# A change to a kernel

A Trainium2 kernel in raw Bass. Each change is traced through the code before it is run; then its result is given, and at the end why.

## The inputs

From the reference program:

~~~python
kernel_name = 'mk_early_fusion_d1_tok_img1024_r4_171921'
~~~

The reference program's inputs, by name, type and shape:

~~~text
x: float32 [16, 3, 112, 112]
txt: float32 [16, 77, 256]
L0_tok_W: float32 [256, 768]
L0_tok_b: float32 [256]
L0_attn_W_attn: float32 [3072, 256]
L0_attn_b_attn: float32 [3072]
L0_attn_W_proj: float32 [256, 1024]
L0_attn_b_proj: float32 [256]
L0_ffn_in_proj_w: float32 [4, 768, 256]
L0_ffn_in_proj_b: float32 [4, 768]
L0_ffn_out_proj_w: float32 [4, 256, 256]
L0_ffn_out_proj_b: float32 [4, 256]
L0_ffn_ln1_w: float32 [4, 256]
L0_ffn_ln1_b: float32 [4, 256]
L0_ffn_lin1_w: float32 [4, 1024, 256]
L0_ffn_lin1_b: float32 [4, 1024]
L0_ffn_lin2_w: float32 [4, 256, 1024]
L0_ffn_lin2_b: float32 [4, 256]
L0_ffn_ln2_w: float32 [4, 256]
L0_ffn_ln2_b: float32 [4, 256]
L0_ffn_gate_w: float32 [4, 256]
L0_ffn_gate_b: float32 [4]
~~~

## The kernel

This version passes the check below. Parts that the changes do not touch are left out, as marked.

~~~python
from contextlib import ExitStack
import concourse.bass as bass
from concourse import mybir
F32 = mybir.dt.float32
F32R = mybir.dt.float32r
U32 = mybir.dt.uint32
ALU = mybir.AluOpType
ACT = mybir.ActivationFunctionType
AX_X = mybir.AxisListType.X
B = 16
T = 126
NI = 49
D = 256
KD = D // 128
NP = 6
H = 16
G = 4
J = H // G
HD = 64
KY = H * HD // 128
ED = D // H
E = 4
K = 2
SLOTS = B * K
DFF = 1024
KF = DFF // 128
# ... lines 27 to 32 stand in the diff
C_ID = 0
C_E16 = C_ID + 128
C_HEAD = C_E16 + B * K
NC = C_HEAD + 2
# ... lines 37 to 42 left out
class Turn:
    def __init__(self, pair, c):
        self.pair, self.c, self.par = pair, c, c % 2
    def n(self, per=1, j=0):
        return self.pair * (2 * per) + (per * self.c + j)
    def halves(self, per, j):
        return self.pair * per + (per * (self.c // 2) + j)
    def back(self, k):
        return Turn(self.pair, self.c - k)
    def first(self):
        return isinstance(self.pair, int) and self.c == 0
def at_least(eng, sem, value):
    if isinstance(value, int) and value <= 0:
        return
    eng.wait_ge(sem, value)
def apart(eng):
    eng.nop(nofuse=True)
class Chain:
    def __init__(self, eng, sem, turn, per):
        self.eng, self.sem, self.turn, self.per, self.j = eng, sem, turn, per, 0
    def __call__(self, ins):
        self.j += 1
        assert self.j <= self.per
        ins.then_inc(self.sem, 1)
        self.eng.wait_ge(self.sem, self.turn.n(self.per, self.j))
        apart(self.eng)
    def end(self):
        assert self.j == self.per, self.j
# ... lines 71 to 77 left out
def pipeline(eng, step, n, depth=3):
    def stages(t):
        return [0 <= t - k < n for k in range(depth)]
    first = depth + 1 + (n - depth - 1) % 2
    for t in range(first):
        step(Turn(0, t), stages(t))
    with eng.Fori(0, (n - first) // 2) as pair:
        for k in range(2):
            step(Turn(pair, first + k), [True] * depth)
    for t in range(n, n + depth - 1):
        step(Turn(0, t), stages(t))
def early_fusion_layer(nc, patches, txt, consts, masks_in, w_tok, b_tok, w_qkv, b_qk, b_v, w_proj, b_proj,
                       w_qk, w_v, w_out, w_l1, w_l2, b_qk_e, b_l1, vec_a, vec_b, gate_w, gate_b, out):
    top = ExitStack()
    with top:
        def sem(name):
            return top.enter_context(nc.semaphore(name))
        def sb(name, shape, dt=F32, ctx=top):
# ... lines 96 to 102 stand in the diff
        va = sb("va", [T, E, NVA])
# ... lines 104 to 109 stand in the diff
        loaded_masks = sem("loaded_masks")
# ... lines 111 to 114 left out
        loaded_bv = sem("loaded_bv")
# ... lines 116 to 121 stand in the diff
                return sb("attn_" + name, shape, dt, ph)
            masks = s1("masks", [T, NM])
            wtok = s1("wtok", [128, NP, D])
            wqkv = s1("wqkv", [128, KD, 3 * H * HD])
# ... lines 126 to 142 left out
            rstd = s1("rstd", [T, 1])
            st2 = s1("st2", [T, 6])
            mv2 = s1("mv2", [T, 2])
            ve2 = s1("ve2", [T, 1])
            zT = s1("zT", [128, KD, T])
            zT_h = s1("zT_h", [128, KD, T], F32R)
            zT_l = s1("zT_l", [128, KD, T], F32R)
            qT = [s1(f"qT{i}", [128, H // 2, T]) for i in range(2)]
            kT = [s1(f"kT{i}", [128, H // 2, T]) for i in range(2)]
            V = [s1(f"V{i}", [T, H, HD + 1]) for i in range(2)]
# ... lines 153 to 159 left out
            att = s1("att", [T, G, J, T])
            nm = s1("nm", [T, G, J])
# ... lines 162 to 167 stand in the diff
            wval_high, wval_low = sem("wval_high"), sem("wval_low")
# ... lines 169 to 173 left out
            set_up, bqs_set, ch_h2 = sem("set_up"), sem("bqs_set"), sem("ch_h2")
# ... lines 175 to 178 left out
            PT_copied, yT_copied = sem("PT_copied"), sem("yT_copied")
# ... lines 180 to 188 stand in the diff
                    def load(a, first=False):
                        if not first:
                            sp.wait_ge(tok_done, a.n(1, -1))
                        sp.dma_start(patch[a.par][:, :, :], patches[a.n()]).then_inc(in_patch[a.par], 16)
                        if not first:
                            sp.wait_ge(hb_done, a.n(1, -1))
                            sp.wait_ge(z_done, a.n(1, -1))
                        sp.dma_start(h[a.par][NI:T, :], txt[a.n()]).then_inc(in_txt[a.par], 16)
                    def load_w(part):
                        cols = slice(part * H * HD, (part + 1) * H * HD)
                        sp.dma_start(wqkv[:, :, cols], w_qkv[:, :, cols]).then_inc(loaded_wqkv[part], 16)
                    load(Turn(0, 0), True)
                    sp.dma_start(wtok[:, :, :], w_tok).then_inc(loaded_tok, 16)
# ... lines 202 to 205 left out
                    sp.dma_start(wproj[:, :, :], w_proj).then_inc(loaded_proj, 16)
# ... lines 207 to 210 left out
                def _(pe):
                    mm = nc.tensor.matmul
# ... lines 213 to 257 left out
                    def scores(c, half):
                        if half == 0:
                            pe.wait_ge(q_copied, c.n(2, 2))
# ... lines 261 to 266 stand in the diff
                                last = mm(heads_ps[half * 2 + q][0:T, j * T:(j + 1) * T], qT[c.par][rows, chunk, :],
                                          kT[c.par][rows, chunk, :], start=True, stop=True)
                                if j == J - 1:
# ... lines 270 to 275 left out
                    def weigh_v(c, g):
                        pe.wait_ge(PT_copied, c.n(4, g + 1))
                        if g == 0:
                            pe.wait_ge(v_copied, c.n(2, 2))
                        for j in range(J):
                            head = g // 2 * 8 + 2 * j + g % 2
# ... lines 282 to 287 stand in the diff
                            c8 = f * 4 + j
                            last = nc.tensor.transpose(heads_ps[2 * f][:, j * T:(j + 1) * T],
                                                       y[:, 2 * c8:2 * c8 + 2, :].rearrange("p a d -> p (a d)"), idT)
                        last.then_inc(yT_done, 1)
                    def project(c, f):
                        pe.wait_ge(yT_low, c.n(2, f + 1))
                        for c8 in range(f * 4, f * 4 + 4):
                            last = three_passes(nc.tensor, x0[0:T, 0:D], (yT_h[:, c8, :], yT_l[:, c8, :]),
                                                (wproj_h[:, c8, :], wproj_l[:, c8, :]), c8 == 0, c8 == KY - 1)
# ... lines 297 to 303 stand in the diff
                            qk_fill(m, 0)
# ... lines 305 to 316 left out
                        if on[1]:
# ... lines 318 to 320 left out
                            mm(x1[0:T, 0:T], masks[:, M_UP:M_UP + T], relu0[:, :],
                               start=True, stop=True).then_inc(ff_done, 1)
                        if on[2]:
                            weigh_v(c, 0)
                            weigh_v(c, 1)
                        if on[0]:
                            tokens(a)
                        if on[2]:
                            transpose_p(c, 2)
                            transpose_p(c, 3)
                        if on[1]:
                            v_fill(m, 0)
# ... lines 333 to 338 stand in the diff
                        if on[2]:
# ... lines 340 to 348 left out
                        if on[0]:
# ... lines 350 to 363 stand in the diff
                        low_part(v, wtok_l[:, k:k + 2, :], wtok[:, k:k + 2, :], wtok_h[:, k:k + 2, :]).then_inc(wtok_low, 1)
                    dve.wait_ge(loaded_btok, 16)
                    def biased_scores(c, g):
# ... lines 367 to 371 left out
                        v.tensor_tensor(att[:, g, :, :], heads_ps[g][0:T, 0:J * T].rearrange("p (j k) -> p j k", j=J),
                                        bm[c.par][:, :].unsqueeze(1).to_broadcast([T, J, T]), ALU.add).then_inc(ch_c, 1)
# ... lines 374 to 388 left out
                    def outputs_of_heads(c, g):
# ... lines 390 to 393 left out
                        v.reciprocal(rden[:, g, :].unsqueeze(2), got[:, :, HD:HD + 1]).then_inc(ch_c, 1)
                        dve.wait_ge(ch_c, c.n(8, 4 + g + 1))
                        yv = y[:, :, :].rearrange("p (f j q) d -> p f q j d", f=2, q=2)
                        v.tensor_tensor(yv[:, g // 2, g % 2, :, :], got[:, :, 0:HD],
                                        rden[:, g, :].unsqueeze(2).to_broadcast([T, J, HD]),
                                        ALU.mult).then_inc(y_done, 1)
                    def tokens_and_stats(a):
                        link = Chain(dve, ch_a, a, 1)
                        dve.wait_ge(tok_done, a.n(1, 1))
                        at_least(dve, hb_done, a.n(1, -1))
                        v.tensor_tensor(h[a.par][0:NI, :], x0[0:NI, 0:D], btok[:, :], ALU.add).then_inc(h_done, 1)
# ... lines 405 to 415 left out
                    def norm(a):
                        dve.wait_ge(stats_done, a.n(1, 1))
                        dve.wait_ge(rstd_done, a.n(1, 1))
                        at_least(dve, zT_done, a.n())
                        v.tensor_scalar(z[:, :], h[a.par][:, :], mv[:, 0:1], rstd[:, 0:1],
                                        ALU.subtract, ALU.mult).then_inc(z_done, 1)
                    def step(t, on):
                        a, m, c, d = t, t.back(1), t.back(2), t.back(3)
                        link = Chain(dve, ch_t, m, 16)
                        def take(rounds):
                            for r in rounds:
                                src = order if r == 0 else left
                                link(v.max(eight[:, :], src[:, :]))
                                link(v.match_replace(left[:, :], eight[:, :], src[:, :], TAKEN))
                        if on[2]:
                            biased_scores(c, 0)
                            biased_scores(c, 1)
# ... lines 433 to 439 stand in the diff
                            apart(dve)
                            v.bn_stats(st2[:, :], hc).then_inc(ch_h2, 1)
                            dve.wait_ge(ch_h2, d.n(2, 2))
                            apart(dve)
                            v.bn_aggr(mv2[:, :], st2[:, :]).then_inc(h2_done, 1)
# ... lines 445 to 451 left out
                        if on[1]:
# ... lines 453 to 456 left out
                            v.scalar_tensor_tensor(out=relu0[:, :], in0=x1[0:T, 0:T], scalar=0.0,
                                                   in1=masks[:, M_KEEP:M_KEEP + T], op0=ALU.max,
                                                   op1=ALU.mult).then_inc(relu_done, 1)
                            copy_k(m, 1)
                            dve.wait_ge(ff_done, m.n(1, 1))
                            link(v.scalar_tensor_tensor(out=order[:, 0:T], in0=x1[0:T, 0:T], scalar=-1.0,
                                                        in1=masks[:, M_ORDER:M_ORDER + T], op0=ALU.mult, op1=ALU.add))
# ... lines 464 to 466 left out
                        if on[1]:
                            take((0, 1))
# ... lines 469 to 480 stand in the diff
                        if on[2]:
# ... lines 482 to 488 stand in the diff
                            copy_v(m, 1)
                            take((5, 6))
                            link(v.scalar_tensor_tensor(out=kept[:, :], in0=left[:, 0:T], scalar=TAKEN,
                                                        in1=idT, op0=ALU.is_equal, op1=ALU.max))
                            v.scalar_tensor_tensor(out=pen[:, :], in0=kept[:, :], scalar=OFF,
                                                   in1=masks[:, M_PEN:M_PEN + T], op0=ALU.mult,
                                                   op1=ALU.add).then_inc(ch_h, 1)
                            dve.wait_ge(ch_h, m.n(1, 1))
                            v.scalar_tensor_tensor(out=bm[m.par][:, :], in0=x1[0:T, 0:T], scalar=-1.0,
                                                   in1=pen[:, :], op0=ALU.mult, op1=ALU.add).then_inc(bm_done, 1)
# ... lines 499 to 501 left out
                def _(act):
                    act.dma_start(cst[:, :], consts).then_inc(loaded_const, 16)
                    act.dma_start(btok[:, :], b_tok.partition_broadcast(NI)).then_inc(loaded_btok, 16)
                    act.dma_start(bproj[:, :], b_proj.partition_broadcast(T)).then_inc(loaded_bproj, 16)
# ... lines 506 to 511 left out
                    act.dma_start(bv[:, :], b_v.partition_broadcast(T)).then_inc(loaded_bv, 16)
                    act.wait_ge(loaded_bqk, 16)
                    a.mul(bqs[:, :], bqk[:, 0:8], HD ** -0.5).then_inc(bqs_set, 1)
# ... lines 515 to 528 left out
                    def copy_pt(c, g):
# ... lines 530 to 532 left out
                        a.copy(PT[:, g, :, :].rearrange("p j k -> p (j k)"), heads_ps[g][0:T, 0:J * T]).then_inc(PT_copied, 1)
                    def copy_yt(c, f):
                        act.wait_ge(yT_done, c.n(2, f + 1))
                        if f == 0:
                            at_least(act, proj_done, c.n())
# ... lines 538 to 543 stand in the diff
                    def step(t, on):
                        a_, m, c = t, t.back(1), t.back(2)
                        if on[2]:
                            exps(c, 0)
                        if on[1]:
                            copy_q(m, 0)
# ... lines 550 to 560 left out
                        if on[2]:
                            copy_pt(c, 2)
                            copy_pt(c, 3)
                            copy_yt(c, 0)
                            copy_yt(c, 1)
                        if on[0]:
                            act.wait_ge(zT_done, a_.n(1, 1))
                            at_least(act, qkv_done, a_.n(6, 0))
                            at_least(act, zT_low, a_.n())
                            a.copy(zT[:, :, :].rearrange("p c k -> p (c k)"), q0[:, 0:KD * T]).then_inc(zT_copied, 1)
                        if a_.first():
                            act.wait_ge(loaded_wqkv[2], 16)
                            a.copy(wval_h[:, :, :], wqkv[:, :, 2 * H * HD:3 * H * HD]).then_inc(wval_high, 1)
                        if m.first():
# ... lines 575 to 580 stand in the diff
                    g.memset(half_exp[:, :], -0.5).then_inc(pool_consts, 1)
                    pool.wait_ge(pool_consts, 1)
                    def step(t, on):
                        a, c = t, t.back(2)
                        if on[0]:
# ... lines 586 to 595 left out
                            link = Chain(pool, ch_pa, a, 1)
# ... lines 597 to 601 left out
                            g.tensor_tensor(rstd[:, :], ve[:, :], half_exp[:, :], ALU.pow).then_inc(rstd_done, 1)
                            apart(pool)
                            g.tensor_tensor(h2[:, bass.ds(a.n(), 1), :].rearrange("p a d -> p (a d)"),
                                            h[a.par][:, :], bproj[:, :], ALU.add).then_inc(hb_done, 1)
# ... lines 606 to 611 left out
                            if a.first():
                                pool.wait_ge(wval_high, 1)
                                low_part(g, wval_l[:, :, :], wqkv[:, :, 2 * H * HD:3 * H * HD], wval_h[:, :, :]).then_inc(wval_low, 1)
                            if t.back(1).first():
# ... lines 616 to 622 stand in the diff
                            mr = mr2[:, bass.ds(c.n(), 1), :].rearrange("p a d -> p (a d)")
# ... lines 624 to 630 stand in the diff
                return sb("moe_" + name, shape, dt, ph)
            wqk_s = [s2(f"wqk_s{i}", [128, KD, 2 * D]) for i in range(2)]
            wl1_s = [s2(f"wl1_s{i}", [128, KD, DFF]) for i in range(2)]
            wl2_h, wl2_l = (s2(f"wl2_{x}", [128, KF, E, D], F32R) for x in "hl")
# ... lines 635 to 645 stand in the diff
            idx8 = s2("idx8", [B, 8], U32)
            ex = s2("ex", [B, 8])
            den = s2("den", [B, 1])
# ... lines 649 to 654 stand in the diff
            eV = [s2(f"eV{i}", [T, H, ED + 1]) for i in range(2)]
# ... lines 656 to 658 left out
            enm = s2("enm", [T, G, J])
            eP = s2("eP", [T, G, J, T])
            ePT = s2("ePT", [T, 2, J, T])
            erd = s2("erd", [T, G, J])
            eo = s2("eo", [T, H, ED])
# ... lines 664 to 670 stand in the diff
            bqk_e = s2("bqk_e", [128, 4, E])
            bq_masked = s2("bq_masked", [128, 2, 2, E])
            bl1 = s2("bl1", [128, KF, E])
            hidden = s2("hidden", [128, 4, T])
            hT_h, hT_l = (s2(f"hT_{x}", [128, KF, T], F32R) for x in "hl")
            st1, st2b = s2("st1", [T, 6]), s2("st2b", [T, 6])
# ... lines 677 to 692 stand in the diff
            eS, eMax, eExp, eT, ePTc = sem("eS"), sem("eMax"), sem("eExp"), sem("eT"), sem("ePTc")
# ... lines 694 to 700 left out
            def expert(eng, s):
                return eng.value_load(chosen[0:1, bass.ds(s.n(), 1)], min_val=0, max_val=E - 1)
            def vec_of(table, e, col, n):
                return table[:, bass.ds(e, 1), col:col + n].rearrange("p e n -> p (e n)")
# ... lines 705 to 718 stand in the diff
                            e = expert(sp, a)
                            at_least(sp, qkT_mm, a.n(1, -1))
                            sp.dma_start(wqk_s[a.par][:, :, :], w_qk[bass.ds(e, 1)].rearrange("e p k n -> p (e k) n")
                                         ).then_inc(in_wqk[a.par], 16)
                        if on[2]:
                            e = expert(sp, c)
                            if isinstance(c.pair, int) and c.c < 2:
                                sp.wait_ge(wl2_low_pool, c.c + 1)
                            at_least(sp, l1_mm, c.n(2, -2))
                            sp.dma_start(wl1_s[c.par][:, :, :], w_l1[bass.ds(e, 1)].rearrange("e p k n -> p (e k) n")
                                         ).then_inc(in_wl1[c.par], 16)
                        if on[6] and o.par == 1:
# ... lines 731 to 764 stand in the diff
                        def scores(half):
                            for j in range(J):
                                for r in (2 * half, 2 * half + 1):
                                    rows = slice(32 * r, 32 * r + 32)
                                    last = mm(heads_ps[r][0:T, j * T:(j + 1) * T], eqT[b.par][rows, j % 2, j // 2, :],
# ... lines 770 to 806 left out
                        def linear2(ks):
                            for k in ks:
                                if k % 4 == 0:
                                    pe.wait_ge(hT_low, c.n(2, k // 4 + 1))
                                high, low = (w[:, k, bass.ds(ec, 1), :].rearrange("p e n -> p (e n)") for w in (wl2_h, wl2_l))
                                last = three_passes(nc.tensor, q0[0:T, 0:D], (hT_h[:, k, :], hT_l[:, k, :]), (high, low),
                                                    k == 0, k == KF - 1)
                            if ks[-1] == KF - 1:
                                last.then_inc(l2_mm, 1)
                        if on[0] and a.par == 0:
                            pe.wait_ge(z2_done, a.halves(1, 1))
# ... lines 818 to 873 left out
                        if on[1]:
# ... lines 875 to 880 left out
                            for k in range(KD):
                                last = nc.tensor.transpose(x0[:, k * T:(k + 1) * T],
# ... lines 883 to 889 stand in the diff
                                pe.wait_ge(hT_cp, c.n(2, 2))
                            elif on[0]:
                                pe.wait_ge(v_cp, a.n(1, 1))
                            for k in range(KD):
                                last = mm(q1[0:T, 0:D], oT[:, k, :],
                                          wout[:, k, bass.ds(eb, 1), :].rearrange("p e n -> p (e n)"),
# ... lines 896 to 902 stand in the diff
                    v = nc.vector
# ... lines 904 to 934 stand in the diff
                    v.reciprocal(rde[:, :], den[:, :]).then_inc(ge_v, 1)
                    dve.wait_ge(ge_v, 7)
                    v.tensor_scalar(gk[:, :], ex[:, 0:K], rde[:, 0:1], None, ALU.mult).then_inc(ge_v, 1)
# ... lines 938 to 947 stand in the diff
                        def greatest(r):
                            dve.wait_ge(eS, b.n(4, r + 1))
                            v.tensor_reduce(enm[:, r, :], heads_ps[r][0:T, 0:J * T].rearrange("p (j k) -> p j k", j=J),
# ... lines 951 to 955 left out
                        if on[3]:
# ... lines 957 to 959 left out
                            v.tensor_tensor(r2[:, :], q0[0:T, 0:D], xb[:, :], ALU.add).then_inc(ch2, 1)
                            dve.wait_ge(ch2, d.n(2, 1))
                            apart(dve)
                            v.bn_stats(st2b[:, :], r2[:, :]).then_inc(ch2, 1)
# ... lines 964 to 969 left out
                        if on[0]:
# ... lines 971 to 979 left out
                            v.tensor_tensor(ekT[a.par][:, :, :], x1[:, KD * T:2 * KD * T].rearrange("p (c k) -> p c k", c=KD),
                                            bqk_e[:, 2:4, bass.ds(e, 1)].to_broadcast([128, KD, T]), ALU.add).then_inc(qkT_cp, 1)
# ... lines 982 to 986 left out
                        def copy_pt(r):
                            dve.wait_ge(eT, b.n(4, r + 1))
                            at_least(dve, ePV, b.n(4, 0) if r < 2 else b.n(4, r - 1))
                            v.tensor_copy(ePT[:, r % 2, :, :].rearrange("p j k -> p (j k)"),
                                          heads_ps[r][0:T, 0:J * T]).then_inc(ePTc, 1)
                        def outputs_of_heads(r):
# ... lines 993 to 1000 left out
                            v.tensor_tensor(ov[:, :, r, :, :], got[:, :, :, 0:ED],
                                            erd[:, r, :].rearrange("p (c q) -> p c q", c=2).unsqueeze(3).to_broadcast([T, 2, 2, ED]),
                                            ALU.mult).then_inc(eY, 1)
# ... lines 1004 to 1027 left out
                        if on[0] and a.par == 1:
                            dve.wait_ge(z2T_done, a.halves(1, 1))
                            dve.wait_ge(zb_done, a.n(1, 1))
                            norm2(z2[:, :], a.halves(1, 1) % B).then_inc(z2_done, 1)
                        if on[1]:
# ... lines 1033 to 1035 left out
                            v.tensor_tensor(r1[:, :], q1[0:T, 0:D], zb[b.par][:, :], ALU.add).then_inc(ch1, 1)
                            dve.wait_ge(ch1, b.n(2, 1))
                            apart(dve)
                            v.bn_stats(st1[:, :], r1[:, :]).then_inc(ch1, 1)
# ... lines 1040 to 1043 left out
                            if b.first():
                                dve.wait_ge(ld_vb, 16)
                            dve.wait_ge(r1_done, b.n(1, 1))
                            dve.wait_ge(rs1_done, b.n(1, 1))
                            v.tensor_scalar(r1[:, :], r1[:, :], mv1[:, 0:1], rs1[:, 0:1],
                                            ALU.subtract, ALU.mult).then_inc(ch3, 1)
                            dve.wait_ge(ch3, b.n(2, 1))
                            v.tensor_tensor(r1[:, :], r1[:, :], vec_of(vb, eb, V_W1, D), ALU.mult).then_inc(ch3, 1)
# ... lines 1052 to 1054 left out
                            v.tensor_tensor(x1s[:, :], r1[:, :], vec_of(vb, eb, V_B1, D), ALU.add).then_inc(x1_done, 1)
                    pipeline(dve, step, SLOTS, 4)
                @block.scalar
                def _(act):
                    a_ = nc.scalar
                    for e in range(E):
                        act.dma_start(stage[e].rearrange("p (k n) -> p k n", k=KF), w_l2[:, :, e, :]).then_inc(in_stage[e], 16)
                    act.dma_start(vb[:, :, :], vec_b.partition_broadcast(T)).then_inc(ld_vb, 16)
# ... lines 1063 to 1079 stand in the diff
                            act.wait_ge(z2T_done, a.halves(1, 1))
                            at_least(act, v_mm, a.n())
                            a_.copy(z2T[:, :, :].rearrange("p c k -> p (c k)"), x0[:, 0:KD * T]).then_inc(z2T_copied, 1)
# ... lines 1083 to 1090 left out
                        def hidden_layer(f):
# ... lines 1092 to 1100 left out
                            a_.copy(hT_h[:, 4 * f:4 * f + 4, :], hidden[:, :, :]).then_inc(hT_cp, 1)
# ... lines 1102 to 1104 left out
                        if on[2]:
# ... lines 1106 to 1108 left out
                            a_.copy(x1T[:, :, :].rearrange("p c k -> p (c k)"), x0[:, 0:KD * T]).then_inc(x1T_cp, 1)
# ... lines 1110 to 1115 left out
                        if on[1]:
                            act.wait_ge(oT_done, b.n(1, 1))
                            at_least(act, out_mm, b.n())
                            a_.copy(oT[:, :, :].rearrange("p c k -> p (c k)"), x0[:, 0:KD * T]).then_inc(oT_cp, 1)
# ... lines 1120 to 1124 left out
                def _(pool):
                    g = nc.gpsimd
                    for e in range(2):
                        pool.wait_ge(wl2_high, e + 1)
# ... lines 1129 to 1135 stand in the diff
                        if on[0]:
                            e = expert(pool, a)
                            pool.wait_ge(z2_done, a.halves(1, 1))
                            at_least(pool, r1_done, a.n(1, -1))
                            apart(pool)
                            g.tensor_tensor(zb[a.par][:, :], z2[:, :], vec_of(va, e, V_OUT, D), ALU.add).then_inc(zb_done, 1)
                        if on[1]:
                            e = expert(pool, b)
                            link = Chain(pool, p1, b, 1)
# ... lines 1145 to 1149 left out
                            g.tensor_tensor(rs1[:, :], ve1[:, :], half_exp[:, :], ALU.pow).then_inc(rs1_done, 1)
# ... lines 1151 to 1154 left out
                        if on[2]:
                            e = expert(pool, c)
                            link = Chain(pool, p2, c, 6)
# ... lines 1158 to 1174 left out
                            g.tensor_tensor(hb, r2[:, :], hb, ALU.add).then_inc(acc_done, 1)
# ... lines 1176 to 1232 left out
~~~

## The check

Each version is built for the chip and then run in the instruction-level simulator with its race detector on. The run must end, and the outputs must be finite and agree with the reference within bounds. A version can fail by a data race, a semaphore race, a deadlock, NaN or inf, wrong values, a read of memory that it has not written, or a refusal by the build. The simulator fills memory that was never written with NaN and refuses most reads of bytes that still belong to an earlier tile.

## Change 1, to the kernel above

~~~diff
--- before.py
+++ after.py
@@ -27,6 +27,7 @@
 BUDGET = 49
 EXTRA = 56 - BUDGET
 EPS = 1e-5
+SUMS = J * (HD + 1)
 FULL = 3.0e38
 TAKEN = -3.4e38
 OFF = 1.0e38
@@ -96,7 +97,6 @@
             return ctx.enter_context(nc.sbuf_tensor(name, shape, dt))
         banks = [top.enter_context(nc.psum_tensor(f"bank{i}", [128, 512], F32)) for i in range(8)]
         heads_ps, q0, q1, x0, x1 = banks[0:4], banks[4], banks[5], banks[6], banks[7]
-        idx_dram = nc.dram_tensor("chosen_experts", [B, K], U32).ap()
         cst = sb("cst", [128, NC])
         wv = sb("wv", [128, KD, E, D])
         wout = sb("wout", [128, KD, E, D])
@@ -104,6 +104,10 @@
         h2 = sb("h2", [T, B, D])
         mr2 = sb("mr2", [T, B, 2])
         half_exp = sb("half_exp", [T, 1])
+        ones = sb("ones", [128, T])
+        mean = sb("mean", [128, KD, B])
+        gw = sb("gw", [128, KD, E])
+        gb = sb("gb", [B, E])
         ident = cst[:, C_ID:C_ID + 128]
         idT = cst[0:T, C_ID:C_ID + T]
         loaded_const = sem("loaded_const")
@@ -116,6 +120,7 @@
         loaded_bproj = sem("loaded_bproj")
         loaded_proj = sem("loaded_proj")
         loaded_experts = sem("loaded_experts")
+        loaded_gate = sem("loaded_gate")
         pool_consts = sem("pool_consts")
         with ExitStack() as ph:
             def s1(name, shape, dt=F32):
@@ -162,6 +167,7 @@
             PT = s1("PT", [T, G, J, T])
             rden = s1("rden", [T, G, J])
             y = s1("y", [T, H, HD])
+            z2 = s1("z2", [T, D])
             yT_h = s1("yT_h", [128, KY, T], F32R)
             yT_l = s1("yT_l", [128, KY, T], F32R)
             wtok_high, wtok_low = sem("wtok_high"), sem("wtok_low")
@@ -180,9 +186,10 @@
             h_done, stats_done, z_done = sem("h_done"), sem("stats_done"), sem("z_done")
             k_copied, v_copied, att_done, y_done = sem("k_copied"), sem("v_copied"), sem("att_done"), sem("y_done")
             relu_done, bm_done, h2_done = sem("relu_done"), sem("bm_done"), sem("h2_done")
-            rstd_done, hb_done, rstd2_done = sem("rstd_done"), sem("hb_done"), sem("rstd2_done")
+            rstd_done, hb_done = sem("rstd_done"), sem("hb_done")
             ch_a, ch_t, ch_c, ch_h = sem("ch_a"), sem("ch_t"), sem("ch_c"), sem("ch_h")
             ch_pa, ch_pc = sem("ch_pa"), sem("ch_pc")
+            z2_set, sum_done, mean_done = sem("z2_set"), sem("sum_done"), sem("mean_done")
             with nc.Block() as block:
                 @block.sync
                 def _(sp):
@@ -261,6 +268,8 @@
                             pe.wait_ge(k_copied, c.n(2, 2))
                             at_least(pe, y_done, c.n(4, 0))
                             at_least(pe, yT_low, c.n(2, 0))
+                        else:
+                            at_least(pe, mean_done, c.n(1, -1))
                         for j in range(J):
                             for q in range(2):
                                 rows, chunk = slice(64 * q, 64 * q + 64), half * 4 + j
@@ -282,6 +291,17 @@
                             last = mm(heads_ps[g][0:T, j * (HD + 1):(j + 1) * (HD + 1)], PT[:, g, j, :],
                                       V[c.par][:, head, :], start=True, stop=True)
                         last.then_inc(pv_done, 1)
+                    def sum_tokens(d, c=None):
+                        pe.wait_ge(z2_set, d.n(1, 1))
+                        if c:
+                            pe.wait_ge(PT_copied, c.n(4, 4))
+                        else:
+                            pe.wait_ge(y_done, d.n(4, 4))
+                            pe.wait_ge(mean_done, d.n())
+                        for k in range(KD):
+                            last = mm(heads_ps[3][:, SUMS + k:SUMS + k + 1], z2[:, k * 128:(k + 1) * 128], ones[0:T, 0:1],
+                                      start=True, stop=True)
+                        last.then_inc(sum_done, 1)
                     def transpose_y(c, f):
                         pe.wait_ge(y_done, c.n(4, 2 * f + 2))
                         for j in range(4):
@@ -297,7 +317,7 @@
                         if f == 1:
                             last.then_inc(proj_done, 1)
                     def step(t, on):
-                        a, m, c = t, t.back(1), t.back(2)
+                        a, m, c, d = t, t.back(1), t.back(2), t.back(3)
                         if on[2]:
                             scores(c, 0)
                         if on[1]:
@@ -333,6 +353,9 @@
                         if on[2]:
                             transpose_y(c, 0)
                             weigh_v(c, 2)
+                        if on[3]:
+                            sum_tokens(d, c if on[2] else None)
+                        if on[2]:
                             weigh_v(c, 3)
                         if on[1]:
                             v_fill(m, 1)
@@ -350,14 +373,15 @@
                             transpose_z(a)
                         if on[2]:
                             project(c, 1)
-                    pipeline(pe, step, B)
+                    pipeline(pe, step, B, 4)
                 @block.vector
                 def _(dve):
                     v = nc.vector
                     v.memset(order[:, T:T + EXTRA], FULL).then_inc(set_up, 1)
                     for i in range(2):
                         v.memset(V[i][:, :, HD:HD + 1], 1.0).then_inc(set_up, 1)
-                    dve.wait_ge(set_up, 3)
+                    v.memset(ones[:, :], 1.0).then_inc(set_up, 1)
+                    dve.wait_ge(set_up, 4)
                     dve.wait_ge(loaded_tok, 16)
                     for k in range(0, NP, 2):
                         dve.wait_ge(wtok_high, k // 2 + 1)
@@ -433,7 +457,7 @@
                         if on[3]:
                             dve.wait_ge(proj_done, d.n(1, 1))
                             dve.wait_ge(hb_done, d.n(1, 1))
-                            at_least(dve, rstd2_done, d.n())
+                            at_least(dve, z2_set, d.n())
                             hc = h2[:, bass.ds(d.n(), 1), :].rearrange("p a d -> p (a d)")
                             v.tensor_tensor(hc, hc, x0[0:T, 0:D], ALU.add).then_inc(ch_h2, 1)
                             dve.wait_ge(ch_h2, d.n(2, 1))
@@ -469,12 +493,16 @@
                         if on[0]:
                             tokens_and_stats(a)
                         if on[1]:
-                            take((2, 3))
+                            take((2,))
                         if on[0]:
                             norm(a)
                         if on[2]:
                             outputs_of_heads(c, 2)
                             outputs_of_heads(c, 3)
+                        if on[3]:
+                            dve.wait_ge(sum_done, d.n(1, 1))
+                            v.tensor_scalar(mean[:, :, bass.ds(d.n(), 1)], heads_ps[3][:, SUMS:SUMS + KD].unsqueeze(2),
+                                            1.0 / T, None, ALU.mult).then_inc(mean_done, 1)
                         if on[1]:
                             if m.first():
                                 dve.wait_ge(loaded_bv, 16)
@@ -482,7 +510,7 @@
                             low_yt(c, 0)
                         if on[1]:
                             copy_v(m, 0)
-                            take((4,))
+                            take((3, 4))
                         if on[2]:
                             low_yt(c, 1)
                         if on[1]:
@@ -538,6 +566,8 @@
                         a.copy(yT_h[:, 4 * f:4 * f + 4, :].rearrange("p c k -> p (c k)"),
                                heads_ps[2 * f][:, 0:4 * T]).then_inc(yT_copied, 1)
                     def load_experts():
+                        act.dma_start(gw[:, :, :], gate_w).then_inc(loaded_gate, 16)
+                        act.dma_start(gb[:, :], gate_b.partition_broadcast(B)).then_inc(loaded_gate, 16)
                         act.dma_start(va[:, :, :], vec_a.partition_broadcast(T)).then_inc(loaded_experts, 16)
                         act.dma_start(wv[:, :, :, :], w_v).then_inc(loaded_experts, 16)
                         act.dma_start(wout[:, :, :, :], w_out).then_inc(loaded_experts, 16)
@@ -575,6 +605,7 @@
                             load_experts()
                     pipeline(act, step, B)
                     act.wait_ge(loaded_experts, 48)
+                    act.wait_ge(loaded_gate, 32)
                 @block.gpsimd
                 def _(pool):
                     g = nc.gpsimd
@@ -616,7 +647,7 @@
                                 pool.wait_ge(wproj_high, 1)
                                 low_part(g, wproj_l[:, :, :], wproj[:, :, :], wproj_h[:, :, :]).then_inc(wproj_low, 1)
                         if on[2]:
-                            link = Chain(pool, ch_pc, c, 1)
+                            link = Chain(pool, ch_pc, c, 3)
                             pool.wait_ge(h2_done, c.n(1, 1))
                             apart(pool)
                             link(g.tensor_scalar(ve2[:, :], mv2[:, 1:2], EPS, None, ALU.add))
@@ -624,7 +655,13 @@
                             apart(pool)
                             g.tensor_copy(mr[:, 0:1], mv2[:, 0:1])
                             apart(pool)
-                            g.tensor_tensor(mr[:, 1:2], ve2[:, :], half_exp[:, :], ALU.pow).then_inc(rstd2_done, 1)
+                            link(g.tensor_tensor(mr[:, 1:2], ve2[:, :], half_exp[:, :], ALU.pow))
+                            at_least(pool, sum_done, c.n())
+                            apart(pool)
+                            link(g.tensor_tensor(z2[:, :], h2[:, bass.ds(c.n(), 1), :].rearrange("p a d -> p (a d)"),
+                                                 mv2[:, 0:1].to_broadcast([T, D]), ALU.subtract))
+                            g.tensor_tensor(z2[:, :], z2[:, :], mr[:, 1:2].to_broadcast([T, D]), ALU.mult).then_inc(z2_set, 1)
+                            link.end()
                     pipeline(pool, step, B)
         with ExitStack() as ph:
             def s2(name, shape, dt=F32):
@@ -635,11 +672,7 @@
             stage = [w[:, :, :].rearrange("p k n -> p (k n)") for w in wl1_s]
             stage += [s2(f"stage{i}", [128, KF * D])[:, :] for i in range(2)]
             vb = s2("vb", [T, E, NVB])
-            gw = s2("gw", [128, KD, E])
-            gb = s2("gb", [B, E])
-            ones = s2("ones", [128, T])
             z2 = s2("z2", [T, D])
-            mean = s2("mean", [128, KD, B])
             lg = s2("lg", [B, 8])
             top8 = s2("top8", [B, 8])
             ntop = s2("ntop", [B, 1])
@@ -649,6 +682,8 @@
             rde = s2("rde", [B, 1])
             gk = s2("gk", [B, K])
             gd = s2("gd", [B, B, K])
+            idx_f = s2("idx_f", [B, K])
+            idx_diag = s2("idx_diag", [B, B, K])
             chosen = s2("chosen", [1, SLOTS], U32)
             gate = s2("gate", [T, SLOTS])
             z2T = s2("z2T", [128, KD, T])
@@ -664,7 +699,6 @@
             oT = s2("oT", [128, KD, T])
             r1 = s2("r1", [T, D])
             r2 = s2("r2", [T, D])
-            zz = [r1, r2]
             x1s = s2("x1s", [T, D])
             xb = s2("xb", [T, D])
             x1T = s2("x1T", [128, KD, T])
@@ -677,16 +711,15 @@
             mv1, mv2b = s2("mv1", [T, 2]), s2("mv2b", [T, 2])
             ve1, ve2b = s2("ve1", [T, 1]), s2("ve2b", [T, 1])
             rs1, rs2 = s2("rs1", [T, 1]), s2("rs2", [T, 1])
-            ld_bias, ld_gate, ld_vb = sem("ld_bias"), sem("ld_gate"), sem("ld_vb")
+            ld_bias, ld_vb = sem("ld_bias"), sem("ld_vb")
             in_stage = [sem(f"in_stage{i}") for i in range(E)]
             wl2_high, wl2_low_pool, wl2_low_dve = sem("wl2_high"), sem("wl2_low_pool"), sem("wl2_low_dve")
             hidden_done, hT_low = sem("hidden_done"), sem("hT_low")
             in_wqk = [sem(f"in_wqk{i}") for i in range(2)]
             in_wl1 = [sem(f"in_wl1{i}") for i in range(2)]
-            ones_set, ge_z, ge_sum, ge_mean = sem("ones_set"), sem("ge_z"), sem("ge_sum"), sem("ge_mean")
             ge_lg, ge_v, ge_ntop, ge_ex = sem("ge_lg"), sem("ge_v"), sem("ge_ntop"), sem("ge_ex")
             ge_diag, ge_bc, ge_gate, ge_idx = sem("ge_diag"), sem("ge_bc"), sem("ge_gate"), sem("ge_idx")
-            idx_out, idx_in = sem("idx_out"), sem("idx_in")
+            ge_idx_diag, ge_idx_row, idx_in = sem("ge_idx_diag"), sem("ge_idx_row"), sem("idx_in")
             z2_done, z2T_done, z2T_copied = sem("z2_done"), sem("z2T_done"), sem("z2T_copied")
             v_mm, v_cp, zb_done = sem("v_mm"), sem("v_cp"), sem("zb_done")
             qkT_mm, qkT_cp, bq_set = sem("qkT_mm"), sem("qkT_cp"), sem("bq_set")
@@ -705,14 +738,8 @@
             with nc.Block() as block:
                 @block.sync
                 def _(sp):
-                    sp.dma_start(gw[:, :, :], gate_w).then_inc(ld_gate, 16)
-                    sp.dma_start(gb[:, :], gate_b.partition_broadcast(B)).then_inc(ld_gate, 16)
                     sp.dma_start(bqk_e[:, :, :], b_qk_e).then_inc(ld_bias, 16)
                     sp.dma_start(bl1[:, :, :], b_l1).then_inc(ld_bias, 16)
-                    sp.wait_ge(ge_idx, 1)
-                    sp.dma_start(idx_dram, idx8[:, 0:K]).then_inc(idx_out, 16)
-                    sp.wait_ge(idx_out, 16)
-                    sp.dma_start(chosen[:, :], idx_dram.rearrange("b k -> (b k)").unsqueeze(0)).then_inc(idx_in, 16)
                     def step(t, on):
                         a, c, o = t, t.back(2), t.back(6)
                         if on[0]:
@@ -731,34 +758,22 @@
                             sp.wait_ge(acc_done, o.n(1, 1))
                             b = o.halves(1, 0)
                             sp.dma_start(out[b], h2[:, bass.ds(b, 1), :].rearrange("p a d -> p (a d)")).then_inc(stored, 16)
-                    sp.wait_ge(idx_in, 16)
+                    sp.wait_ge(idx_in, 1)
                     pipeline(sp, step, SLOTS, 7)
                     sp.wait_ge(stored, 16 * B)
                 @block.tensor
                 def _(pe):
                     mm = nc.tensor.matmul
-                    pe.wait_ge(ones_set, 1)
-                    def sums(b):
-                        pe.wait_ge(ge_z, b.n(1, 1))
-                        at_least(pe, ge_mean, b.n(1, -1))
-                        for c in range(KD):
-                            last = mm((x0, x1)[b.par][:, c:c + 1], zz[b.par][:, c * 128:(c + 1) * 128], ones[0:T, 0:1],
-                                      start=True, stop=True)
-                        last.then_inc(ge_sum, 1)
-                    for k in range(2):
-                        sums(Turn(0, k))
-                    with pe.Fori(0, B // 2 - 1) as pair:
-                        for k in range(2):
-                            sums(Turn(pair, 2 + k))
-                    pe.wait_ge(ge_mean, B)
-                    pe.wait_ge(ld_gate, 32)
                     for c in range(KD):
                         last = mm(x0[0:B, 0:E], mean[:, c, :], gw[:, c, :], start=(c == 0), stop=(c == KD - 1))
                     last.then_inc(ge_lg, 1)
+                    pe.wait_ge(ge_idx_diag, 1)
+                    mm(x0[0:1, 2 * T:2 * T + SLOTS], ones[0:B, 0:1], idx_diag[:, :, :].rearrange("p b k -> p (b k)"),
+                       start=True, stop=True).then_inc(ge_idx_row, 1)
                     pe.wait_ge(ge_diag, 1)
                     mm(x1[0:T, 0:SLOTS], ones[0:B, :], gd[:, :, :].rearrange("p b k -> p (b k)"),
                        start=True, stop=True).then_inc(ge_bc, 1)
-                    pe.wait_ge(idx_in, 16)
+                    pe.wait_ge(idx_in, 1)
                     pe.wait_ge(ge_gate, 1)
                     def step(t, on):
                         a, b, c = t, t.back(1), t.back(2)
@@ -883,7 +898,7 @@
                                                            eo[:, 8 * k:8 * k + 8, :].rearrange("p h d -> p (h d)"), idT)
                             last.then_inc(oT_done, 1)
                         if on[2]:
-                            linear2(range(2, 4))
+                            linear2(range(2, 5))
                         if on[1]:
                             pe.wait_ge(oT_cp, b.n(1, 1))
                             if on[2]:
@@ -896,7 +911,7 @@
                                           start=(k == 0), stop=(k == KD - 1))
                             last.then_inc(out_mm, 1)
                         if on[2]:
-                            linear2(range(4, KF))
+                            linear2(range(5, KF))
                     pipeline(pe, step, SLOTS)
                 @block.vector
                 def _(dve):
@@ -904,31 +919,26 @@
                     v.memset(lg[:, :], -FULL).then_inc(ge_v, 1)
                     for i in range(2):
                         v.memset(eV[i][:, :, ED:ED + 1], 1.0).then_inc(ge_v, 1)
-                    v.memset(ones[:, :], 1.0).then_inc(ones_set, 1)
                     def norm2(dst, b):
                         mr = mr2[:, bass.ds(b, 1), :].rearrange("p a d -> p (a d)")
                         return v.tensor_scalar(dst, h2[:, bass.ds(b, 1), :].rearrange("p a d -> p (a d)"),
                                                mr[:, 0:1], mr[:, 1:2], ALU.subtract, ALU.mult)
-                    for i in range(2):
-                        norm2(zz[i][:, :], i).then_inc(ge_z, 1)
-                    with dve.Fori(0, B // 2 - 1) as pair:
-                        for k in range(2):
-                            b = Turn(pair, 2 + k)
-                            dve.wait_ge(ge_sum, b.n(1, -1))
-                            norm2(zz[k][:, :], b.n()).then_inc(ge_z, 1)
-                    dve.wait_ge(ld_bias, 32)
-                    for q in range(2):
-                        v.tensor_scalar(bq_masked[:, q, :, :], bqk_e[:, 0:2, :], cst[:, C_HEAD + q:C_HEAD + q + 1], None,
-                                        ALU.mult).then_inc(bq_set, 1)
+                    norm2(z2[:, :], 0).then_inc(z2_done, 1)
                     dve.wait_ge(ge_lg, 1)
                     dve.wait_ge(ge_v, 3)
-                    dve.wait_ge(ld_gate, 32)
                     v.tensor_tensor(lg[:, 0:E], x0[0:B, 0:E], gb[:, :], ALU.add).then_inc(ge_v, 1)
                     dve.wait_ge(ge_v, 4)
                     v.max(top8[:, :], lg[:, :]).then_inc(ge_v, 1)
                     dve.wait_ge(ge_v, 5)
                     v.max_index(idx8[:, :], top8[:, :], lg[:, :]).then_inc(ge_idx, 1)
                     v.tensor_scalar(ntop[:, :], top8[:, 0:1], -1.0, None, ALU.mult).then_inc(ge_ntop, 1)
+                    dve.wait_ge(ge_idx, 1)
+                    v.tensor_copy(idx_f[:, :], idx8[:, 0:K]).then_inc(ge_idx, 1)
+                    dve.wait_ge(ge_idx, 2)
+                    v.tensor_tensor(idx_diag[:, :, :], cst[0:B, C_E16:C_E16 + B * K].rearrange("p (b k) -> p b k", k=K),
+                                    idx_f[:, :].unsqueeze(1).to_broadcast([B, B, K]), ALU.mult).then_inc(ge_idx_diag, 1)
+                    dve.wait_ge(ge_idx_row, 1)
+                    v.tensor_copy(chosen[:, :], x0[0:1, 2 * T:2 * T + SLOTS]).then_inc(idx_in, 1)
                     dve.wait_ge(ge_ex, 1)
                     v.tensor_reduce(den[:, :], ex[:, :], AX_X, ALU.add).then_inc(ge_v, 1)
                     dve.wait_ge(ge_v, 6)
@@ -938,10 +948,13 @@
                     dve.wait_ge(ge_v, 8)
                     v.tensor_tensor(gd[:, :, :], cst[0:B, C_E16:C_E16 + B * K].rearrange("p (b k) -> p b k", k=K),
                                     gk[:, :].unsqueeze(1).to_broadcast([B, B, K]), ALU.mult).then_inc(ge_diag, 1)
-                    norm2(z2[:, :], 0).then_inc(z2_done, 1)
                     dve.wait_ge(ge_bc, 1)
                     v.tensor_copy(gate[:, :], x1[0:T, 0:SLOTS]).then_inc(ge_gate, 1)
-                    dve.wait_ge(idx_in, 16)
+                    dve.wait_ge(idx_in, 1)
+                    dve.wait_ge(ld_bias, 32)
+                    for q in range(2):
+                        v.tensor_scalar(bq_masked[:, q, :, :], bqk_e[:, 0:2, :], cst[:, C_HEAD + q:C_HEAD + q + 1], None,
+                                        ALU.mult).then_inc(bq_set, 1)
                     dve.wait_ge(bq_set, 2)
                     def step(t, on):
                         a, b, c, d = t, t.back(1), t.back(2), t.back(3)
@@ -1063,17 +1076,12 @@
                     def high_weights(e):
                         act.wait_ge(in_stage[e], 16)
                         a_.copy(wl2_h[:, :, e, :], stage[e].rearrange("p (k n) -> p k n", k=KF)).then_inc(wl2_high, 1)
-                    with act.Fori(0, B // 2) as pair:
-                        for k in range(2):
-                            b = Turn(pair, k)
-                            act.wait_ge(ge_sum, b.n(1, 1))
-                            a_.mul(mean[:, :, bass.ds(b.n(), 1)], (x0, x1)[k][:, 0:KD].unsqueeze(2), 1.0 / T).then_inc(ge_mean, 1)
                     act.wait_ge(ge_ntop, 1)
                     a_.activation(ex[:, :], top8[:, :], ACT.Exp, bias=ntop[:, 0:1]).then_inc(ge_ex, 1)
                     high_weights(0)
                     high_weights(1)
                     act.wait_ge(ld_bias, 32)
-                    act.wait_ge(idx_in, 16)
+                    act.wait_ge(idx_in, 1)
                     def step(t, on):
                         a, b, c = t, t.back(1), t.back(2)
                         if on[0] and a.par == 0:
@@ -1129,7 +1137,7 @@
                         low_part(g, wl2_l[:, :, e, :], stage[e].rearrange("p (k n) -> p k n", k=KF),
                                  wl2_h[:, :, e, :]).then_inc(wl2_low_pool, 1)
                     pool.wait_ge(ge_gate, 1)
-                    pool.wait_ge(idx_in, 16)
+                    pool.wait_ge(idx_in, 1)
                     pool.wait_ge(ld_vb, 16)
                     def step(t, on):
                         a, b, c = t, t.back(1), t.back(2)
~~~

### Trace

1. The hunks, in order.
- `SUMS = J * (HD + 1)` = 4·65 = 260.
- `idx_dram` goes. `ones`, `mean`, `gw`, `gb` move to the outer stack. `loaded_gate` is new.
- Phase 1 gains `z2` [126, 256] and `z2_set`, `sum_done`, `mean_done`. `rstd2_done` goes.
- PE phase 1: `scores` half 1 waits on `mean_done`, `sum_tokens` writes bank 3 columns 260 and 261, and depth is 4.
- DVE phase 1: memset of `ones`, `set_up` to 4, the `mv2` guard becomes `z2_set`, `take` rounds are regrouped, and a `mean` write reads bank 3.
- ACT: two gate loads and a wait for 32.
- Pool: chain `ch_pc` goes from 1 to 3, and `z2` is computed.
- Phase 2: the sums loops go on PE, DVE and ACT. The DRAM round trip of indices becomes `idx_f`, `idx_diag`, a matmul into x0[0:1, 252:284] and a DVE copy to `chosen`. `idx_in` counts 1.
- PE `linear2` is split 2..4 and 5..7. `bq_masked` and the first `z2` norm move.

2. Trips of `pipeline(pe, step, B, 4)`. `first` = 5 + 11 % 2 = 6, the loop has (16−6)//2 = 5 pairs covering t = 6..15, and the tail is t = 16, 17, 18. `on[3]` holds for t = 3..18, so there are 16 sums. `stages` returns four entries. DVE already uses `on[3]`. `if c:` tests a `Turn` with no `__len__` or `__bool__`, so it is true.

3. Bank 3 before the sum. At t = 10, c = 8 and d = 7. `sum_tokens` waits `PT_copied` ≥ 36, so ACT has finished reading bank 3 for c = 8. Could DVE still be reading it? The y reads of c = 7 ended before `scores(8, 0)` (`y_done` ≥ 32). The `mean` read of d = 6 ended before `scores(8, 1)`, which waits `c.n(1, -1)` = 7. The biased-score reads of c = 8 precede the probabilities that were transposed. The bank is free.

4. Bank 3 after the sum. `weigh_v(c, 3)` writes columns 0..259, and the sums sit at 260 and 261. `transpose_y` uses `heads_ps[2 * f]`, banks 0 and 2. Does a `start=True` damage the sums? The Trainium skill's PSUM page says that it clears bits and not data, and no group here is left open. DVE reads bank 3 in `outputs_of_heads(c, 3)` and then in `mean`. Both waits lie beyond PE's last write there: `pv_done` for the group follows `weigh_v(c, 3)`, which PE issues after the sum. The next PE writes there are `scores(c+1, 1)`, held by `mean_done`. For c = 9 the value is 8, meaning d = 0..7, which step 10 on DVE produces. No PE write meets a DVE read.

5. Ends. At t = 2 no sum runs. At t = 3 c = 1, and `mean_done` ≥ 0 is skipped, rightly. At t = 4 the wait is ≥ 1, from d = 0 in step 3. At t = 18 c is absent: the waits are `y_done` ≥ 64 and `mean_done` ≥ 15, both reached in DVE step 17.

6. Does the new cross-engine traffic form a cycle? In step t PE waits `z2_set` ≥ t−2. Pool makes that in its step t−1 from `h2_done` ≥ t−2, which DVE makes in step t after `biased_scores(c, 1)`. DVE there needs `proj_done` ≥ t−2 (PE step t−1), `hb_done`, and `z2_set` ≥ t−3 (Pool step t−2). Pool's `sum_done` ≥ t−3 comes from PE step t−1. DVE's `norm(a)` waits for `rstd_done` of Pool step t, behind that `z2`, which depends only on items already passed. DVE's wait for `sum_done` ≥ t−2 follows `outputs_of_heads(c, 3)`, and PE issues the sum before `weigh_v(c, 3)`. At the end Pool t = 17 needs `sum_done` ≥ 15 (PE step 17), and PE step 18 needs `z2_set` 16. No cycle.

7. Pool data. `Chain(pool, ch_pc, c, 3)`: links are `ve2`, the power and the subtraction, so `link.end()` sees 3. The in-place multiply follows a wait. `z2` is overwritten only after `sum_done` ≥ c. The subtraction reads `mv2`, and the next `bn_aggr` is behind `z2_set` ≥ d. Operands are all SBUF, legal for Pool. `h2[c]` is complete at `h2_done`.

8. `ones` is written on DVE before `wait_ge(set_up, 4)`, with 1 + 2 + 1 increments. PE reads it after `z2_set`, which follows `h2_done` and so the memset. The `sum_tokens` matmul has stationary [126, 128], moving [126, 1] and output [128, 1]. DVE reads [128, 2, 1] into `mean[:, :, ds]`, the same shape, all 128 partitions written.

9. `take((2,))` and later `take((3, 4))`: the rounds still run 0..6 in order, and the links per token are unchanged. Only `copy_v` and neighbours move relative to them; they use other buffers.

10. Gate loads. Both DMAs add 16 to `loaded_gate`, and `act.wait_ge(loaded_gate, 32)` needs both in full. Phase 2 reads of `gw`, `gb` and `mean` come after the block ends, as with `wv`. The growth is about 1.7 KB per partition in phase 1, and the total cannot be formed from the printed lines.

11. Index path. `max_index` brings `ge_idx` to 1, the u32 to fp32 copy to 2, and `idx_diag` waits for 2. `cst[0:B, C_E16..]` selects the diagonal as for `gd`, so each column of the product sums one value 0..3 with fifteen zeros: exact. The output is [1, 32] at columns 252..283 of bank 6, inside 512. DVE has finished reading the logits there before `ge_idx_diag`. The u32 copy into `chosen` is exact and raises `idx_in` to 1. PE's next write is to x1, and further x0 writes wait for `idx_in`. SP, ACT, Pool, PE and DVE all wait for 1. A cycle on PE? It waits `ge_idx_diag`, then `ge_diag`, the same order in which DVE issues them.

12. Removed waits. The ACT loop supplied `ge_mean`, and its only waiters went too. `zz` has no printed reader left. `ge_v` still reads 3, 4, 5, 6, 7, 8. `norm2(z2, 0)` now comes early, and the phase 2 `z2` has no earlier reader. `bq_masked` follows `ld_bias` ≥ 32 and is awaited by `bq_set` ≥ 2.

13. `linear2(range(2, 5))`: k = 4 now waits `hT_low` ≥ 2(c+1) before the output product. Could that half need `out_mm` of b? ACT's `hT_cp` for it was already demanded before `out_mm`. The low half's producer lines are left out. If Pool made it behind its `on[1]` work, which needs the output product, the earlier wait for k = 0 would already have hung. On DVE the `out_mm` consumer is the `r1` addition, and the printed tail after it (statistics, `r1`, `x1s`) leaves gaps of only three or four lines among dependent steps. This points to the low part standing before it. `oT_done`, which ACT may wait for first, is incremented before this call. The accumulation in q0 keeps its order, with k = 0 starting and k = 7 ending. No cycle shows, though the deciding line is unseen.

14. Weighing. No certain fault was found. The riskiest new access is the sum in bank 3 among scores, transposes and head outputs. It is closed by `pe.wait_ge(PT_copied, c.n(4, 4))` before and `at_least(pe, mean_done, c.n(1, -1))` after. The remaining doubts are the unseen `hT_low` producer and the space total. The forecast is a pass.

Verdict before the run: it passes the check (chance of passing: 85 in 100).

### Result

The version passed the check.

## Why change 1 passed

A near version failed with a data race:

~~~text
PsumBankConflict: PSUM bank conflict (core 0): PE WRITE(bank7) and the earlier DVE READ(bank7) both use PSUM bank 7, partitions 0-31, and nothing orders them: the earlier instruction is DVE instruction #98 and engine PE is only synchronized with DVE instructions through #96.
[cut]
~~~

From that version to this one (the hunks that bear on the fault; 6 others are left out):

~~~diff
--- before.py
+++ after.py
@@ -28,4 +28,5 @@
 EXTRA = 56 - BUDGET
 EPS = 1e-5
+SUMS = J * (HD + 1)
 FULL = 3.0e38
 TAKEN = -3.4e38
@@ -270,4 +269,6 @@
                             at_least(pe, y_done, c.n(4, 0))
                             at_least(pe, yT_low, c.n(2, 0))
+                        else:
+                            at_least(pe, mean_done, c.n(1, -1))
                         for j in range(J):
                             for q in range(2):
@@ -291,9 +292,13 @@
                                       V[c.par][:, head, :], start=True, stop=True)
                         last.then_inc(pv_done, 1)
-                    def sum_tokens(d):
+                    def sum_tokens(d, c=None):
                         pe.wait_ge(z2_set, d.n(1, 1))
-                        at_least(pe, mean_done, d.n())
+                        if c:
+                            pe.wait_ge(PT_copied, c.n(4, 4))
+                        else:
+                            pe.wait_ge(y_done, d.n(4, 4))
+                            pe.wait_ge(mean_done, d.n())
                         for k in range(KD):
-                            last = mm(x1[:, 2 * T + k:2 * T + k + 1], z2[:, k * 128:(k + 1) * 128], ones[0:T, 0:1],
+                            last = mm(heads_ps[3][:, SUMS + k:SUMS + k + 1], z2[:, k * 128:(k + 1) * 128], ones[0:T, 0:1],
                                       start=True, stop=True)
                         last.then_inc(sum_done, 1)
@@ -341,6 +346,4 @@
                         if on[0]:
                             tokens(a)
-                        if on[3]:
-                            sum_tokens(d)
                         if on[2]:
                             transpose_p(c, 2)
@@ -351,4 +354,7 @@
                             transpose_y(c, 0)
                             weigh_v(c, 2)
+                        if on[3]:
+                            sum_tokens(d, c if on[2] else None)
+                        if on[2]:
                             weigh_v(c, 3)
                         if on[1]:
@@ -494,4 +500,8 @@
                             outputs_of_heads(c, 2)
                             outputs_of_heads(c, 3)
+                        if on[3]:
+                            dve.wait_ge(sum_done, d.n(1, 1))
+                            v.tensor_scalar(mean[:, :, bass.ds(d.n(), 1)], heads_ps[3][:, SUMS:SUMS + KD].unsqueeze(2),
+                                            1.0 / T, None, ALU.mult).then_inc(mean_done, 1)
                         if on[1]:
                             if m.first():
@@ -584,7 +594,4 @@
                             copy_yt(c, 0)
                             copy_yt(c, 1)
-                        if on[3]:
-                            act.wait_ge(sum_done, d.n(1, 1))
-                            a.mul(mean[:, :, bass.ds(d.n(), 1)], x1[:, 2 * T:2 * T + KD].unsqueeze(2), 1.0 / T).then_inc(mean_done, 1)
                         if on[0]:
                             act.wait_ge(zT_done, a_.n(1, 1))
~~~

The easiest place to break was the token sum's PSUM bank. The near version wrote `x1[:, 2 * T + k:...]` right after `tokens(a)`, waiting only for `z2_set` and `mean_done`. In that step DVE also reads `x1[0:T, 0:T]` (bank 7) after `ff_done`. Neither wait covers that read: the `z2_set` that PE awaits grows out of `h2_done`, earlier in the DVE step. The message says that PE is synchronized only through #96 while the bank 7 read is #98. The likely read is the one that fills `order`; the message gives the bank, the partitions and instruction numbers, but not the source line. Different columns do not help: the rule, in the message and the Trainium skill's PSUM page, is bank by quadrant.

This version writes `heads_ps[3]`, columns 260 and 261, between `weigh_v(c, 2)` and `weigh_v(c, 3)`. `pe.wait_ge(PT_copied, c.n(4, 4))` puts it after ACT's copy of that bank and, through the attention chain (partly left out), after DVE's score reads. Without a `c`, `y_done` and `mean_done` stand in. DVE reads the sum after `outputs_of_heads(c, 3)`, and `at_least(pe, mean_done, c.n(1, -1))` holds back the next `scores(c, 1)`: at c = 9 it waits for 8, so sums 0 to 7 are read. The former ACT read of the sum in bank 7 is gone too.

On a chip. No chip run of this version is shown, and a pass in the simulator leaves that open.

The trace in hindsight. The forecast was right. Steps 3 to 5 decided it: the bank 3 write is fenced on both sides, with 36 for `PT_copied` at c = 8, 8 for `mean_done` at c = 9, and 64 and 15 at t = 18, all recounted. One clause of step 4 is false: it puts both DVE waits beyond PE's last write to bank 3, but `sum_done` is raised before `weigh_v(c, 3)`. While a `c` is present, the `mean` read is kept off that write by its place after `outputs_of_heads(c, 3)`, not by its own wait. The conclusion of the step stands. Steps 3 and 4 leaned on left-out lines for the link from DVE's score reads to `PT_copied` and for the `pv_done` wait in `outputs_of_heads`. Step 13 guessed where the `hT_low` producer stands, and step 10 could not form the space total. The pass settles, for the simulator and the build, that `linear2(range(2, 5))` does not hang and that the buffers fit.

To carry over. When a small matmul result is put in spare columns of a PSUM bank in use, list every other engine's reads and writes of that whole bank, those of earlier pipeline steps included, and find for each engine a wait that covers the last one before the write, and another that protects the result until it is read.
